# Attention in the macaron kernel: zero-padded V, accumulation of all head groups into one PSUM tile, and the regrouped head order and semaphores that go with it

A Trainium2 kernel in raw Bass, reviewed for correctness before it was run.

## The reference

~~~python
import numpy as np
import jax
import jax.numpy as jnp
def _softmax(x, axis=-1):
    return jax.nn.softmax(x, axis=axis)
def _gelu(x):
    return jax.nn.gelu(x, approximate=True)
def _silu(x):
    return jax.nn.silu(x)
def _sigmoid(x):
    return jax.nn.sigmoid(x)
def _layernorm(x, axis=-1, eps=1e-05):
    m = jnp.mean(x, axis=axis, keepdims=True)
    v = jnp.var(x, axis=axis, keepdims=True)
    return (x - m) / jnp.sqrt(v + eps)
def _scatter_add(tgt, idx, src, axis=0):
    return tgt.at[idx].add(src)
def _segment_sum(src, seg, n):
    return jax.ops.segment_sum(src, seg, n)
kernel_name = 'mk_macaron_d1_jaxref_r8_457fb9'
def setup_inputs(seed: int=0):
    np.random.seed(seed)
    _w = jnp.asarray
    def _L0_attn_setup():
        import jax, jax.numpy as jnp
        import numpy as np
        D_MODEL = 128
        NUM_HEADS = 16
        HEAD_DIM = D_MODEL // NUM_HEADS
        LN_EPS = 1e-05
        def _layernorm(x, gamma, beta):
            mu = jnp.mean(x, axis=-1, keepdims=True)
            var = jnp.mean(jnp.square(x - mu), axis=-1, keepdims=True)
            return (x - mu) * jax.lax.rsqrt(var + LN_EPS) * gamma + beta
        key = jax.random.key(seed)
        ks = jax.random.split(key, 7)
        B, S, D = (2, 256, D_MODEL)
        x = jax.random.normal(ks[0], (B, S, D), dtype=jnp.float32)
        lim1 = 1.0 / np.sqrt(D)
        W1 = jax.random.uniform(ks[1], (D, 4 * D), minval=-lim1, maxval=lim1, dtype=jnp.float32)
        b1 = jax.random.uniform(ks[2], (4 * D,), minval=-lim1, maxval=lim1, dtype=jnp.float32)
        W2 = jax.random.uniform(ks[3], (D, D), minval=-lim1, maxval=lim1, dtype=jnp.float32)
        b2 = jax.random.uniform(ks[4], (D,), minval=-lim1, maxval=lim1, dtype=jnp.float32)
        gamma = jnp.ones((D,), dtype=jnp.float32)
        beta = jnp.zeros((D,), dtype=jnp.float32)
        return {'x': x, 'W1': W1, 'b1': b1, 'W2': W2, 'b2': b2, 'gamma': gamma, 'beta': beta}
    _L0_attn_in = _L0_attn_setup()
    def _L0_ffn_setup():
        import jax, jax.numpy as jnp
        import numpy as np
        D_MODEL = 128
        D_FF = 512
        NUM_EXPERTS = 8
        TOP_K = 2
        B, S = (4, 512)
        key = jax.random.key(seed)
        ks = jax.random.split(key, 7)
        s_dm = 1.0 / np.sqrt(D_MODEL)
        s_ff = 1.0 / np.sqrt(D_FF)
        return {'x': jax.random.normal(ks[0], (B, S, D_MODEL), jnp.float32), 'router_w': jax.random.normal(ks[1], (D_MODEL, NUM_EXPERTS), jnp.float32) * s_dm, 'router_b': jnp.zeros((NUM_EXPERTS,), jnp.float32), 'w1': jax.random.normal(ks[2], (NUM_EXPERTS, D_MODEL, D_FF), jnp.float32) * s_dm, 'b1': jnp.zeros((NUM_EXPERTS, D_FF), jnp.float32), 'w2': jax.random.normal(ks[3], (NUM_EXPERTS, D_FF, D_MODEL), jnp.float32) * s_ff, 'b2': jnp.zeros((NUM_EXPERTS, D_MODEL), jnp.float32)}
    _L0_ffn_in = _L0_ffn_setup()
    _d = {'L0_attn_x': _L0_attn_in['x'], 'L0_attn_W1': _L0_attn_in['W1'], 'L0_attn_b1': _L0_attn_in['b1'], 'L0_attn_W2': _L0_attn_in['W2'], 'L0_attn_b2': _L0_attn_in['b2'], 'L0_attn_gamma': _L0_attn_in['gamma'], 'L0_attn_beta': _L0_attn_in['beta'], 'L0_ffn_router_w': _L0_ffn_in['router_w'], 'L0_ffn_router_b': _L0_ffn_in['router_b'], 'L0_ffn_w1': _L0_ffn_in['w1'], 'L0_ffn_b1': _L0_ffn_in['b1'], 'L0_ffn_w2': _L0_ffn_in['w2'], 'L0_ffn_b2': _L0_ffn_in['b2']}
    _x0 = _d['L0_attn_x']
    _d['L0_attn_x'] = jax.random.normal(jax.random.fold_in(jax.random.key(seed), 1), (8, 256, 128), dtype=_x0.dtype)
    del _x0
    return _d
def reference(L0_attn_x, L0_attn_W1, L0_attn_b1, L0_attn_W2, L0_attn_b2, L0_attn_gamma, L0_attn_beta, L0_ffn_router_w, L0_ffn_router_b, L0_ffn_w1, L0_ffn_b1, L0_ffn_w2, L0_ffn_b2):
    def _L0_attn_ref(x, W1, b1, W2, b2, gamma, beta):
        import jax, jax.numpy as jnp
        import numpy as np
        D_MODEL = 128
        NUM_HEADS = 16
        HEAD_DIM = D_MODEL // NUM_HEADS
        LN_EPS = 1e-05
        def _layernorm(x, gamma, beta):
            mu = jnp.mean(x, axis=-1, keepdims=True)
            var = jnp.mean(jnp.square(x - mu), axis=-1, keepdims=True)
            return (x - mu) * jax.lax.rsqrt(var + LN_EPS) * gamma + beta
        B, S, D = x.shape
        H, Dh = (NUM_HEADS, HEAD_DIM)
        x_proj = jax.nn.silu(x @ W1 + b1)
        u, v, q, k = jnp.split(x_proj, 4, axis=-1)
        qh = q.reshape(B, S, H, Dh)
        kh = k.reshape(B, S, H, Dh)
        vh = v.reshape(B, S, H, Dh)
        scores = jnp.einsum('bqhd,bkhd->bhqk', qh, kh)
        attn = jax.nn.silu(scores) / S
        av = jnp.einsum('bhqk,bkhd->bqhd', attn, vh).reshape(B, S, D)
        y = _layernorm(av * u, gamma, beta) @ W2 + b2
        return y
    def _L0_ffn_ref(x, router_w, router_b, w1, b1, w2, b2):
        import jax, jax.numpy as jnp
        import numpy as np
        D_MODEL = 128
        D_FF = 512
        NUM_EXPERTS = 8
        TOP_K = 2
        B, S = (4, 512)
        Bx, Sx, D = x.shape
        xf = x.reshape(-1, D)
        logits = xf @ router_w + router_b
        top_w, sel = jax.lax.top_k(logits, TOP_K)
        gates = jax.nn.softmax(top_w, axis=-1)
        def body(i, acc):
            h = jax.nn.gelu(xf @ w1[i] + b1[i], approximate=False)
            out_i = h @ w2[i] + b2[i]
            gate_i = jnp.sum(gates * (sel == i), axis=-1, keepdims=True)
            return acc + out_i * gate_i
        out = jax.lax.fori_loop(0, NUM_EXPERTS, body, jnp.zeros_like(xf))
        return out.reshape(Bx, Sx, D)
    x = L0_attn_x
    x = x + 0.5 * _L0_ffn_ref(_layernorm(x, axis=-1), L0_ffn_router_w, L0_ffn_router_b, L0_ffn_w1, L0_ffn_b1, L0_ffn_w2, L0_ffn_b2)
    x = x + _L0_attn_ref(_layernorm(x, axis=-1), L0_attn_W1, L0_attn_b1, L0_attn_W2, L0_attn_b2, L0_attn_gamma, L0_attn_beta)
    x = x + 0.5 * _L0_ffn_ref(_layernorm(x, axis=-1), L0_ffn_router_w, L0_ffn_router_b, L0_ffn_w1, L0_ffn_b1, L0_ffn_w2, L0_ffn_b2)
    return x
_drawn_inputs = setup_inputs
def setup_inputs(seed=0):
    import zlib
    import numpy as np
    out = dict(_drawn_inputs(seed))
    spreads = {'L0_attn_gamma': (1.0, 0.2),
     'L0_attn_beta': (0.0, 0.1),
     'L0_ffn_router_b': (0.0, 0.1),
     'L0_ffn_b1': (0.0, 0.1),
     'L0_ffn_b2': (0.0, 0.1)}
    factors = {}
    for name, (base, spread) in spreads.items():
        noise = np.random.default_rng([zlib.crc32(name.encode()), seed]).standard_normal(out[name].shape)
        drawn = base * np.exp(spread * noise) if base else spread * noise
        out[name] = jnp.asarray(drawn.astype(out[name].dtype))
    for name, factor in factors.items():
        out[name] = (out[name] * factor).astype(out[name].dtype)
    return out
~~~

## The kernel before

This version passed the check below.

Parts that the change does not touch are left out, as marked.

~~~python
from contextlib import ExitStack
import numpy as np
import concourse.bass as bass
from concourse import mybir
F32 = mybir.dt.float32
F32R = mybir.dt.float32r
F16 = mybir.dt.float16
BF16 = mybir.dt.bfloat16
I32 = mybir.dt.int32
U32 = mybir.dt.uint32
ALU = mybir.AluOpType
ACT = mybir.ActivationFunctionType
AX = mybir.AxisListType
P = 128
D = 128
BATCH, SEQ = 8, 256
TOKENS = BATCH * SEQ
TILES = TOKENS // P
TPB = SEQ // P
HEADS, HD = 16, 8
HG = 4
GROUPS = HEADS // HG
REP = 4
EXPERTS, FF = 8, 512
CHUNKS = FF // P
TOPK = 2
SLOT_TILES = 40
MAP_STEP = 8
RING = 4
AHEAD = 5
EPS = 1e-5
RSQRT_SEED = 0x5F3759DF
NEWTON = 3
C_W1, C_W2, C_B1, C_B2 = 0, FF, 2 * FF, 2 * FF + CHUNKS
RECORD = C_B2 + D
class Steps:
    def __init__(self, engine, semaphore):
        self.engine, self.semaphore, self.count, self.turn = engine, semaphore, 0, 0
    def mark(self, instruction):
        instruction.then_inc(self.semaphore, 1)
# ... lines 41 to 48 left out
    def leave(self, turns):
        assert self.count - self.start == self.per_turn, (self.count - self.start, self.per_turn)
        self.count, self.turn = self.start + turns * self.per_turn, 0
def wait(engine, semaphore, value):
    if not isinstance(value, int) or value > 0:
        engine.wait_ge(semaphore, value)
def macaron(nc, x, W1, b1, W2, b2, gamma, beta, router_w, router_b, w1, fb1, w2, fb2, out):
    ctx = ExitStack()
    with ctx:
        def sb(name, shape, dt=F32):
            return ctx.enter_context(nc.sbuf_tensor(name, shape, dt))
        def sem(name):
            return ctx.enter_context(nc.semaphore(name))
        xn_rows = nc.dram_tensor("xn_rows", [TOKENS, D], F32).ap()
        y_rows = nc.dram_tensor("y_rows", [TOPK * TOKENS + SLOT_TILES * P, D], F32).ap()
        ident = sb("ident", [P, P])
        ones = sb("ones", [P, P])
        ones_h = sb("ones_h", [P, P], BF16)
# ... lines 67 to 70 left out
        spare_row = sb("spare_row", [P, SLOT_TILES])
        quarter = sb("quarter", [P, HG])
        ones8 = sb("ones8", [P, EXPERTS])
        records = sb("records", [P, EXPERTS, RECORD])
# ... lines 75 to 88 left out
        X = sb("X", [P, TILES, D])
# ... lines 90 to 94 left out
        LG = sb("LG", [P, TILES, EXPERTS])
# ... lines 96 to 116 left out
        YL = region[:].rearrange("p (t j d) -> p t j d", j=TOPK, d=D)
        A = region[:].rearrange("p (n j q) -> p n j q", j=HG, q=SEQ)
# ... lines 119 to 128 left out
        XG = sb("XG", [P, RING, D])
        XT = sb("XT", [P, RING, P])
        WB = sb("WB", [P, RING, RECORD])
        HT = sb("HT", [P, 2, CHUNKS, P])
        YG = sb("YG", [P, RING, D])
        XTr = HT[:].rearrange("p a c q -> p a (c q)")
        XA = sb("XA", [P, TPB, D])
        xt_hi = sb("xt_hi", [P, SEQ], F32R)
        xt_lo = sb("xt_lo", [P, SEQ], F32R)
        QK = sb("QK", [P, 2, SEQ])
        qk_hi = sb("qk_hi", [P, 2, SEQ], F32R)
        qk_lo = sb("qk_lo", [P, 2, SEQ], F32R)
        uv_pre = sb("uv_pre", [P, TPB, 2 * D])
        U = sb("U", [P, TILES, D])
        XN = U
        VP = sb("VP", [P, 2, TPB, D + 32])
        KS = sb("KS", [P, 2, GROUPS, SEQ], F32R)
        QS = sb("QS", [P, GROUPS, SEQ])
        QM = sb("QM", [P, 2, GROUPS, HG, SEQ], F32R)
        AT = sb("AT", [P, GROUPS, SEQ])
        Z = sb("Z", [P, TPB, D])
        YT = sb("YT", [P, TPB, P])
        zst = sb("zst", [P, TPB, 6])
        z_sum = sb("z_sum", [P, TPB])
        z_diff = sb("z_diff", [P, TPB])
        z_var = sb("z_var", [P, TPB])
        z_half = sb("z_half", [P, TPB])
        z_step = sb("z_step", [P, TPB])
        z_rstd = sb("z_rstd", [P, TPB])
        Y = sb("Y", [P, TPB, D])
        PS = ctx.enter_context(nc.psum_tensor("PS", [P, 8, 512], F32))
        names = """made passed loaded router_in  bias_ps bias_out set_up spread_zero dve_own
            ln_x xn_ready x_t_ps x_t_out logits_ps tops_diff exp_top chosen_made counts_ps
            load_made map_ps src_staged xg_t_ps xt_ready w_staged up_ps gelu_out down_ps y_ready y_loaded
            dst_staged x_out x_final ln_ready xn_attn xa_ready x_biased xt_ps xt_split qk_ps qk_act uv_ps uv_biased uv_act qk_split rep_ps rep_out qm_ready
            s_ps s_act av_ps at_out z_ps z_gated z_centred yt_ps yt_out y_ps y_out stored stored_xn""".split()
        S = {n: sem(n) for n in names}
        gathered = [sem(f"gathered{k}") for k in range(RING)]
# ... lines 167 to 172 left out
        LOADS = 9
        MADE = 16
# ... lines 175 to 177 left out
        OWN_PER_PAIR = 2 * 17
        QTR = TILES // 4
# ... lines 180 to 217 left out
        def _(pool):
            def make(ins):
                ins.then_inc(made, 1)
            make(pool.memset(ident[:], 0.0))
            make(pool.memset(before[:], 1.0))
            make(pool.memset(ones[:], 1.0))
            make(pool.memset(ones_h[:], 1.0))
            make(pool.memset(quarter[:], 1.0))
            make(pool.memset(ones8[:], 1.0))
            make(pool.iota(iota[:], pattern=[[1, P]], base=0, channel_multiplier=0,
                           allow_small_or_imprecise_dtypes=True))
            make(pool.iota(token_id[:], pattern=[[P, TILES]], base=0, channel_multiplier=1,
                           allow_small_or_imprecise_dtypes=True))
            make(pool.iota(rank_of[:], pattern=[[-1, EXPERTS]], base=EXPERTS, channel_multiplier=0,
                           allow_small_or_imprecise_dtypes=True))
            make(pool.iota(spare_row[:], pattern=[[P, SLOT_TILES]], base=TOPK * TOKENS + 1, channel_multiplier=1,
                           allow_small_or_imprecise_dtypes=True))
            make(pool.memset(running[:, 0:1], 0.0))
            pool.wait_ge(made, 11)
            make(pool.affine_select(out=ident[:], in_=ident[:], compare_op=ALU.not_equal, fill=1.0, base=0,
                                    pattern=[[-1, P]], channel_multiplier=1))
            make(pool.affine_select(out=before[:], in_=before[:], compare_op=ALU.is_gt, fill=0.0, base=0,
                                    pattern=[[1, P]], channel_multiplier=-1))
            make(pool.memset(VP[:, :, :, D:D + 32], 0.0))
            make(pool.affine_select(out=quarter[:], in_=quarter[:], compare_op=ALU.is_ge, fill=0.0, base=0,
                                    pattern=[[-32, HG]], channel_multiplier=1))
            pool.wait_ge(made, MADE - 1)
            make(pool.affine_select(out=quarter[:], in_=quarter[:], compare_op=ALU.is_ge, fill=0.0, base=31,
                                    pattern=[[32, HG]], channel_multiplier=-1))
            pool.memset(spread[:].bitcast(F32), 0.0).then_inc(spread_zero, 1)
            pool.wait_ge(loaded, 16 * LOADS)
            pool.tensor_copy(beta_all[:], cols[:, 1:2].to_broadcast([P, P])).then_inc(set_up, 1)
            pool.tensor_scalar(w_out_g[:], w_out[:], cols[:, 0:1], 1.0, ALU.mult, ALU.mult).then_inc(set_up, 1)
            pool.tensor_copy(w_in_hi[:], w_in[:]).then_inc(set_up, 1)
            pool.wait_ge(set_up, 3)
            pool.tensor_tensor(w_in_lo[:], w_in[:], w_in_hi[:].bitcast(F32), ALU.subtract).then_inc(set_up, 1)
            pool.wait_ge(spread_zero, 1)
            pool.wait_ge(made, MADE)
            picks = ident[:].rearrange("p (h d) -> p h d", d=HD)
            for part, copies in enumerate(((0, 1), (2, 3), (0, 2), (1, 3))):
                to = spread[:, part, :, :].rearrange("p g (j r d) -> p (g j) r d", r=REP, d=HD)
                for r in copies:
                    last = pool.tensor_copy(to[:, :, r, :], picks)
            last.then_inc(set_up, 1)
            def ffn(f):
                n0, r0 = f * SLOT_TILES, f * (SLOT_TILES // RING)
                def gather(s, k):
                    pool.wait_ge(S["src_staged"], s + (n0 + 1))
                    pool.sem_inc(S["passed"], 1)
                    pool.indirect_dma_start(XG[:, k, :], None, xn_rows,
                                            bass.IndirectOffsetOnAxis(ap=src_s[k][:], axis=0)).then_inc(gathered[k], 16)
                def scatter(s, k):
                    pool.wait_ge(S["y_ready"], s + (n0 + 1))
                    pool.sem_inc(S["passed"], 1)
                    pool.indirect_dma_start(y_rows, bass.IndirectOffsetOnAxis(ap=dst_s[k][:], axis=0),
                                            YG[:, k, :], None).then_inc(scattered[k], 16)
                def group(g, is_last=False, before_last=False):
                    for k in range(RING):
                        if not is_last and not (before_last and k + AHEAD >= 2 * RING):
                            gather(g * RING + k + AHEAD, (k + AHEAD) % RING)
                        scatter(g * RING + k, k)
# ... lines 279 to 285 left out
                group(SLOT_TILES // RING - 1, is_last=True)
            def masks(b, par):
                for r in range(2):
                    pool.wait_ge(S["rep_out"], b * 4 + (r + 1))
                    if r == 0:
                        wait(pool, S["s_ps"], (b - 1) * 8)
                    pool.sem_inc(S["passed"], 1)
                    for j in range(HG):
                        last = pool.tensor_scalar(QM[:, par, 2 * r:2 * r + 2, j, :], QS[:, 2 * r:2 * r + 2, :],
                                                  quarter[:, j:j + 1], 1.0, ALU.mult, ALU.mult)
                    last.then_inc(S["qm_ready"], 1)
            def prepare(b):
                wait(pool, S["xt_ps"], b)
                pool.sem_inc(S["passed"], 1)
                pool.tensor_copy(XA[:], XN[:, bass.ds(b * TPB, TPB), :]).then_inc(S["xa_ready"], 1)
            ffn(0)
            pool.wait_ge(S["xn_attn"], 1)
# ... lines 303 to 321 left out
        def _(pe):
# ... lines 323 to 342 left out
            def turn_rows(f, c):
                if f == 0:
                    pe.wait_ge(x_in[c], 16)
                else:
                    pe.wait_ge(S["x_final"], 1 if c < 3 else 2)
                wait(pe, S["x_t_out"], 4 * f + c - 1)
                for k in range(QTR):
                    mm = pe.transpose(PS[:, c % 2, k * P:(k + 1) * P], X[:, c * QTR + k, :], ident[:])
                mm.then_inc(S["x_t_ps"], 1)
            def router_products(f, c):
                pe.wait_ge(S["x_t_out"], 4 * f + c + 1)
                for k in range(QTR):
                    t = c * QTR + k
                    mm = pe.matmul(PS[:, 3, t * EXPERTS:(t + 1) * EXPERTS], XTr[:, c % 2, k * P:(k + 1) * P], rw[:],
                                   start=True, stop=True)
                mm.then_inc(S["logits_ps"], 1)
            def ffn(f):
                n0 = f * SLOT_TILES
# ... lines 361 to 375 left out
                for n in range(TOPK * TILES):
                    if n % MAP_STEP == 0:
                        pe.wait_ge(S["load_made"], (TOPK * TILES * f + n) // MAP_STEP + 1)
                    mm = pe.matmul(PS[:, 5, 0:2 * SLOT_TILES], in_tile[:, n, :],
                                   tile_load[:, n, :, :].rearrange("p a s -> p (a s)"),
                                   start=(n == 0), stop=(n == TOPK * TILES - 1))
                mm.then_inc(S["map_ps"], 1)
                keep_warm(12)
                if f == 0:
                    pe.wait_ge(bias_out, 5)
                def turn(s, k, g):
                    pe.wait_ge(gathered[k], (g + (f * SLOT_TILES // RING + 1)) * 16)
                    wait(pe, S["xt_ready"], s + (n0 - 1))
                    pe.transpose(PS[:, k % 2, 0:P], XG[:, k, :], ident[:]).then_inc(S["xg_t_ps"], 1)
                def up(s, k):
                    pe.wait_ge(S["xt_ready"], s + (n0 + 1))
                    pe.wait_ge(S["w_staged"], s + (n0 + 1))
                    wait(pe, S["gelu_out"], (s + (n0 - 1)) * CHUNKS)
                    for c in range(CHUNKS):
                        mm = pe.matmul(PS[:, 2 + k % 2, c * P:(c + 1) * P], WB[:, k, C_W1 + c:C_W1 + FF:CHUNKS],
                                       XT[:, k, :], start=True, stop=True)
                    mm.then_inc(S["up_ps"], 1)
                def down(s, k):
                    wait(pe, S["y_ready"], s + (n0 - 1))
                    for c in range(CHUNKS):
                        pe.wait_ge(S["gelu_out"], (s + n0) * CHUNKS + (c + 1))
                        mm = pe.matmul(PS[:, 4 + k % 2, 0:D], HT[:, k % 2, c, :],
                                       WB[:, k, C_W2 + c * D:C_W2 + (c + 1) * D],
                                       start=(c == 0), stop=(c == CHUNKS - 1))
                    mm.then_inc(S["down_ps"], 1)
                def group(g, is_last):
                    for k in range(RING):
                        if not (is_last and k + 2 >= RING):
                            turn(g * RING + k + 2, (k + 2) % RING, g + (k + 2) // RING)
                        if not (is_last and k + 1 >= RING):
                            up(g * RING + k + 1, (k + 1) % RING)
                        down(g * RING + k, k)
# ... lines 413 to 419 left out
            def project(b, part):
                if part == "turn":
                    pe.wait_ge(S["xa_ready"], b + 1)
                    if isinstance(b, int) and b < 3:
                        wait(pe, S["rep_out"], 4 * (b - 1) + 3)
                    else:
                        pe.wait_ge(S["yt_out"], b - 2)
                    for t in range(TPB):
                        mm = pe.transpose(PS[:, 5, t * P:(t + 1) * P], XA[:, t, :], ident[:])
                    mm.then_inc(S["xt_ps"], 1)
                elif part == "qk":
                    pe.wait_ge(S["xt_split"], b + 1)
                    if isinstance(b, int) and b < 3:
                        wait(pe, S["rep_out"], 4 * b)
                    else:
                        pe.wait_ge(S["y_out"], b - 2)
                    for c in range(2):
                        q = slice((2 + c) * D, (3 + c) * D)
                        for n, (w, m) in enumerate(((w_in_hi, xt_hi), (w_in_hi, xt_lo), (w_in_lo, xt_hi))):
                            mm = pe.matmul(PS[:, 4, c * SEQ:(c + 1) * SEQ], w[:, q], m[:], start=(n == 0), stop=(n == 2))
                    mm.then_inc(S["qk_ps"], 1)
                else:
                    pe.wait_ge(S["rep_out"], b * 4 + 1)
                    wait(pe, S["z_gated"], b * 2 - 2)
                    for t in range(TPB):
                        q = slice(t * P, (t + 1) * P)
                        for n, (m, w) in enumerate(((xt_hi, w_in_hi), (xt_lo, w_in_hi), (xt_hi, w_in_lo))):
                            mm = pe.matmul(PS[:, 4, t * 2 * D:(t + 1) * 2 * D], m[:, q], w[:, 0:2 * D],
                                           start=(n == 0), stop=(n == 2))
                    mm.then_inc(S["uv_ps"], 1)
            def replicate(b, r):
                c, bank = r // 2, (4, 5, 5, 4)[r]
                if r == 0:
                    pe.wait_ge(S["qk_split"], b + 1)
                elif r == 1:
                    wait(pe, S["z_gated"], b * 2 - 3)
                elif r == 2:
                    pe.wait_ge(S["rep_out"], b * 4 + 2)
                else:
                    pe.wait_ge(S["uv_biased"], b + 1)
                for h in range(2):
                    g = 2 * (r % 2) + h
                    pe.matmul(PS[:, bank, h * SEQ:(h + 1) * SEQ], spread[:, 2 * c, g, :], qk_hi[:, c, :],
                              start=True, stop=False)
                    mm = pe.matmul(PS[:, bank, h * SEQ:(h + 1) * SEQ], spread[:, 2 * c + 1, g, :], qk_lo[:, c, :],
                                   start=False, stop=True)
                mm.then_inc(S["rep_ps"], 1)
            def scores(b, par, n):
                g, kt = n // 2, n % 2
                if n % 4 == 0:
                    pe.wait_ge(S["qm_ready"], b * 2 + (n // 4 + 1))
                    pe.wait_ge(S["rep_out"], b * 4 + (n // 4 + 3))
                wait(pe, S["s_act"], b * 8 + (n - 1))
                for h in range(2):
                    mm = pe.matmul(PS[:, 2 * (n % 2) + h, :], KS[:, par, g, kt * P:(kt + 1) * P],
                                   QM[:, par, g, 2 * h:2 * h + 2, :].rearrange("p j q -> p (j q)"),
                                   start=True, stop=True)
                mm.then_inc(S["s_ps"], 1)
            def attend(b, par, g):
                pe.wait_ge(S["uv_act"], b + 1)
                if g % 2 == 0:
                    wait(pe, S["at_out"], b * 2 + (g // 2 - 1))
                pe.wait_ge(S["s_act"], b * 8 + (2 * g + 2))
                for kt in range(TPB):
                    for j in range(HG):
                        h = (HG * g + j) * HD
                        mm = pe.matmul(PS[32 * j:32 * j + 32, 6 + g // 2, (g % 2) * SEQ:(g % 2 + 1) * SEQ],
                                       VP[:, par, kt, h:h + 32], A[:, (2 * g + kt) % 4, j, :],
                                       start=(kt == 0), stop=(kt == TPB - 1), tile_position=(0, 32 * j))
                mm.then_inc(S["av_ps"], 1)
            def back(b, t):
                if t == 0:
                    pe.wait_ge(S["at_out"], b * 2 + 2)
                if isinstance(b, int) and b >= BATCH - 2:
                    pe.wait_ge(S["y_out" if t else "yt_out"], b)
                elif t == 0:
                    pe.wait_ge(S["xt_split"], b + 3)
                else:
                    pe.wait_ge(S["rep_out"], b * 4 + 9)
                for g in range(GROUPS):
                    mm = pe.transpose(PS[:, 5 - t, g * P:(g + 1) * P], AT[:, g, t * P:(t + 1) * P], ident[:])
                mm.then_inc(S["z_ps"], 1)
            def output(b, part):
                if part == "turn":
                    pe.wait_ge(S["z_centred"], b + 1)
                    if not isinstance(b, int) or b < BATCH - 2:
                        pe.wait_ge(S["rep_out"], b * 4 + 11)
                    for t in range(TPB):
                        mm = pe.transpose(PS[:, 5, t * P:(t + 1) * P], Z[:, t, :], ident[:])
                    mm.then_inc(S["yt_ps"], 1)
                else:
                    pe.wait_ge(S["yt_out"], b + 1)
                    if not isinstance(b, int) or b < BATCH - 2:
                        pe.wait_ge(S["rep_out"], b * 4 + 12)
                    for t in range(TPB):
                        mm = pe.matmul(PS[:, 4, t * D:(t + 1) * D], YT[:, t, :], w_out_g[:], start=True, stop=True)
                    mm.then_inc(S["y_ps"], 1)
            def step(b, par, older=True, newer=2):
                scores(b, par, 0)
                scores(b, par, 1)
                if older:
                    attend(b - 1, 1 - par, 3)
                scores(b, par, 2)
                if newer:
                    replicate(b + 1, 0)
                attend(b, par, 0)
                if older:
                    back(b - 1, 0)
                scores(b, par, 3)
                if older:
                    back(b - 1, 1)
                if newer:
                    replicate(b + 1, 1)
                scores(b, par, 4)
                if newer:
                    project(b + 1, "uv")
                attend(b, par, 1)
                if newer:
                    replicate(b + 1, 2)
                scores(b, par, 5)
                if newer:
                    replicate(b + 1, 3)
                if older:
                    output(b - 1, "turn")
                scores(b, par, 6)
                if newer > 1:
                    project(b + 2, "turn")
                attend(b, par, 2)
                if older:
                    output(b - 1, "out")
                scores(b, par, 7)
                if newer > 1:
                    project(b + 2, "qk")
            def attention():
# ... lines 554 to 567 left out
                project(1, "qk")
                step(0, 0, older=False)
                step(1, 1)
                with pe.Fori(1, BATCH // 2 - 1) as i:
                    step(i * 2, 0)
                    step(i * 2 + 1, 1)
                step(BATCH - 2, 0, newer=1)
                step(BATCH - 1, 1, newer=0)
                b = BATCH - 1
                attend(b, 1, 3)
                pe.wait_ge(S["s_act"], 8 * BATCH)
                turn_rows(1, 0)
                back(b, 0)
                back(b, 1)
                turn_rows(1, 1)
                router_products(1, 0)
                turn_rows(1, 2)
                output(b, "turn")
                router_products(1, 1)
                output(b, "out")
                router_products(1, 2)
            ffn(0)
            attention()
            ffn(1)
        @block.scalar
        def _(act):
# ... lines 594 to 598 left out
            def ffn(f):
                n0 = f * SLOT_TILES
                for c in range(4):
                    act.wait_ge(S["x_t_ps"], 4 * f + c + 1)
                    wait(act, S["logits_ps"], 4 * f + c - 1)
                    act.copy(XTr[:, c % 2, :], PS[:, c % 2, :]).then_inc(S["x_t_out"], 1)
                def copy_biases():
# ... lines 606 to 622 left out
                def gelu(s, k):
                    wait(act, S["down_ps"], s + (n0 - 1))
                    act.wait_ge(S["up_ps"], s + (n0 + 1))
                    for c in range(CHUNKS):
# ... lines 627 to 633 left out
            def silu_scores(b, n):
                act.wait_ge(S["s_ps"], b * 8 + (n + 1))
                if n % 2 == 0:
                    wait(act, S["av_ps"], b * 4 + (n // 2 - 1))
                act.activation(A[:, n % 4, :, :].rearrange("p j q -> p (j q)"),
                               PS[:, 2 * (n % 2):2 * (n % 2) + 2, :].rearrange("p a q -> p (a q)"),
                               ACT.Silu).then_inc(S["s_act"], 1)
            def silu_qk(b):
                act.wait_ge(S["qk_ps"], b + 1)
                wait(act, S["qk_split"], b)
                for c in range(2):
                    a = act.activation(QK[:, c, :], PS[:, 4, c * SEQ:(c + 1) * SEQ], ACT.Silu, bias=cols[:, 4 + c:5 + c])
                a.then_inc(S["qk_act"], 1)
            def silu_uv(b, par):
                act.wait_ge(S["uv_biased"], b + 1)
                wait(act, S["av_ps"], (b - 1) * 4)
                act.activation(U[:, bass.ds(b * TPB, TPB), :], uv_pre[:, :, 0:D], ACT.Silu)
                act.activation(VP[:, par, :, 0:D], uv_pre[:, :, D:2 * D], ACT.Silu).then_inc(S["uv_act"], 1)
            def copy_keys(b, par, r):
                act.wait_ge(S["rep_ps"], b * 4 + (r + 1))
                wait(act, S["s_ps"], (b - 1) * 8)
                act.copy(KS[:, par, 2 * (r - 2):2 * (r - 1), :],
                         PS[:, 7 - r, :].rearrange("p (g q) -> p g q", g=2)).then_inc(S["rep_out"], 1)
            def step(b, par, newer=2):
                for n in range(5):
                    silu_scores(b, n)
                if newer:
                    copy_keys(b + 1, 1 - par, 2)
                silu_scores(b, 5)
                if newer:
                    copy_keys(b + 1, 1 - par, 3)
                silu_scores(b, 6)
                if newer:
                    silu_uv(b + 1, 1 - par)
                silu_scores(b, 7)
                if newer > 1:
# ... lines 670 to 677 left out
            step(1, 1)
            with act.Fori(1, BATCH // 2 - 1) as i:
                step(i * 2, 0)
                step(i * 2 + 1, 1)
            step(BATCH - 2, 0, newer=1)
            step(BATCH - 1, 1, newer=0)
            ffn(1)
        @block.vector
        def _(dve):
# ... lines 687 to 711 left out
            def ffn(f):
# ... lines 713 to 768 left out
                N = TOPK * TILES
# ... lines 770 to 800 left out
                def stage_src(s, k):
                    wait(dve, S["xg_t_ps"], s + (n0 - 3))
                    dve.tensor_copy(src_s[k][:], src_row[:, bass.ds(s, 1)]).then_inc(S["src_staged"], 1)
                def stage_weights(s, k):
                    wait(dve, S["y_ready"], s + (n0 - 3))
                    e = dve.value_load(tile_expert[0:1, bass.ds(s, 1)], min_val=0, max_val=EXPERTS - 1)
                    dve.tensor_copy(WB[:, k, :], records[:, bass.ds(e, 1), :].rearrange("p a r -> p (a r)")
                                    ).then_inc(S["w_staged"], 1)
                def evacuate_x(s, k):
                    dve.wait_ge(S["xg_t_ps"], s + (n0 + 1))
                    wait(dve, S["up_ps"], s + (n0 - 3))
                    dve.tensor_copy(XT[:, k, :], PS[:, k % 2, 0:P]).then_inc(S["xt_ready"], 1)
                def evacuate_y(s, k, g):
                    wait(dve, scattered[k], (g + f * (SLOT_TILES // RING)) * 16)
                    dve.tensor_copy(dst_s[k][:], dst_row[:, bass.ds(s, 1)]).then_inc(S["dst_staged"], 1)
                    dve.wait_ge(S["down_ps"], s + (n0 + 1))
                    dve.wait_ge(S["w_staged"], s + (n0 + 1))
# ... lines 818 to 866 left out
            def split_x(b):
                dve.wait_ge(S["xt_ps"], b + 1)
                wait(dve, S["uv_ps"], b)
                link(dve.tensor_copy(xt_hi[:], PS[:, 5, 0:SEQ]))
                dve.tensor_tensor(xt_lo[:], PS[:, 5, 0:SEQ], xt_hi[:].bitcast(F32), ALU.subtract).then_inc(S["xt_split"], 1)
            def split_qk_high(b):
                dve.wait_ge(S["qk_act"], b + 1)
                wait(dve, S["rep_ps"], b * 4)
                own.mark(dve.tensor_copy(qk_hi[:], QK[:]))
            def split_qk_low(b):
                own.settle()
                dve.tensor_tensor(qk_lo[:], QK[:], qk_hi[:].bitcast(F32), ALU.subtract).then_inc(S["qk_split"], 1)
            def bias_uv(b):
                dve.wait_ge(S["uv_ps"], b + 1)
                wait(dve, S["uv_act"], b)
                dve.tensor_tensor(uv_pre[:], PS[:, 4, :].rearrange("p (t d) -> p t d", t=TPB),
                                  uvb_all[:].unsqueeze(1).to_broadcast([P, TPB, 2 * D]), ALU.add).then_inc(S["uv_biased"], 1)
            def copy_queries(b, r):
                dve.wait_ge(S["rep_ps"], b * 4 + (r + 1))
                wait(dve, S["qm_ready"], b * 2 + (r - 1))
                dve.tensor_copy(QS[:, 2 * r:2 * r + 2, :], PS[:, 4 + r, :].rearrange("p (g q) -> p g q", g=2)
                                ).then_inc(S["rep_out"], 1)
            def copy_heads(b, h):
                dve.wait_ge(S["av_ps"], b * 4 + (2 * h + 2))
                wait(dve, S["z_ps"], b * 2)
                dve.tensor_copy(AT[:, 2 * h:2 * h + 2, :], PS[:, 6 + h, :].rearrange("p (g q) -> p g q", g=2)
                                ).then_inc(S["at_out"], 1)
            def gate(b, t):
                dve.wait_ge(S["z_ps"], b * 2 + (t + 1))
                if t == 0:
                    wait(dve, S["yt_ps"], b)
                heads = PS[:, 5 - t, :].rearrange("p (h r) -> p h r", r=32)[:, :, 0:HD]
                u = U[:, bass.ds(b * TPB + t, 1), :].rearrange("p a (h r) -> p (a h) r", r=HD)
                dve.scalar_tensor_tensor(out=Z[:, t, :].rearrange("p (h r) -> p h r", r=HD), in0=heads,
                                         scalar=0.5 / SEQ, in1=u, op0=ALU.mult, op1=ALU.mult).then_inc(S["z_gated"], 1)
            def z_stats(b):
                dve.wait_ge(S["z_gated"], b * 2 + 2)
                for t in range(TPB):
                    n = dve.bn_stats(zst[:, t, :], Z[:, t, :])
                own.mark(n)
            def z_sums():
                own.settle()
                dve.tensor_tensor(z_diff[:], zst[:, :, 1], zst[:, :, 4], ALU.subtract)
                dve.tensor_tensor(z_var[:], zst[:, :, 2], zst[:, :, 5], ALU.add)
                own.mark(dve.tensor_tensor(z_sum[:], zst[:, :, 1], zst[:, :, 4], ALU.add))
            def z_centre():
# ... lines 913 to 936 left out
            def copy_yt(b):
                dve.wait_ge(S["yt_ps"], b + 1)
                wait(dve, S["y_ps"], b)
                dve.tensor_copy(YT[:], PS[:, 5, 0:SEQ].rearrange("p (t d) -> p t d", t=TPB)).then_inc(S["yt_out"], 1)
            def copy_y(b):
                dve.wait_ge(S["y_ps"], b + 1)
                dve.tensor_copy(Y[:], PS[:, 4, 0:TPB * D].rearrange("p (t d) -> p t d", t=TPB)).then_inc(S["y_out"], 1)
            def add_y(b):
                own.settle()
                dve.wait_ge(S["y_out"], b + 1)
                dve.wait_ge(S["x_biased"], 1)
                for t in range(TPB):
                    xt = X[:, bass.ds(b * TPB + t, 1), :].rearrange("p a d -> p (a d)")
                    n = dve.scalar_tensor_tensor(out=xt, in0=Y[:, t, :], scalar=z_rstd[:, t:t + 1], in1=xt,
                                                 op0=ALU.mult, op1=ALU.add)
                own.mark(n)
            def step(b, older=True, newer=2, root=True):
                if older:
                    copy_heads(b - 1, 1)
                if root:
                    root_square()
                if newer:
                    copy_queries(b + 1, 0)
                if root:
                    root_scale()
                if older:
                    gate(b - 1, 0)
                if root:
                    root_refine()
                if older:
                    gate(b - 1, 1)
                if root:
                    root_square()
                if older:
                    z_stats(b - 1)
                if newer:
                    copy_queries(b + 1, 1)
                if root:
                    root_scale()
                if older:
                    z_sums()
                if root:
                    root_refine()
                if root:
                    root_square()
                if newer:
                    bias_uv(b + 1)
                if older:
                    z_centre()
                if root:
                    root_scale()
                copy_heads(b, 0)
                if older:
                    z_variance()
                if root:
                    root_refine()
                if older:
                    copy_yt(b - 1)
                if newer > 1:
                    split_x(b + 2)
                if root:
                    add_y(b - 2)
                if older:
                    root_seed()
                    copy_y(b - 1)
# ... lines 1002 to 1009 left out
            def attention():
# ... lines 1011 to 1020 left out
                split_qk_low(1)
                step(0, older=False, root=False)
                step(1, root=False)
                with dve.Fori(0, BATCH // 2 - 2) as i:
                    own.enter(i, OWN_PER_PAIR)
                    step(i * 2 + 2)
                    step(i * 2 + 3)
                own.leave(BATCH // 2 - 2)
                step(BATCH - 2, newer=1)
                step(BATCH - 1, newer=0)
                b = BATCH - 1
                own.settle()
                dve.sem_inc(S["x_final"], 1)
                copy_heads(b, 1)
                gate(b, 0)
                gate(b, 1)
                z_stats(b)
                z_sums()
                z_centre()
                z_variance()
                copy_yt(b)
                root()
                add_y(b - 1)
                root_seed()
                for n in range(NEWTON):
# ... lines 1046 to 1063 left out
INPUTS = ["L0_attn_x", "L0_attn_W1", "L0_attn_b1", "L0_attn_W2", "L0_attn_b2", "L0_attn_gamma", "L0_attn_beta",
          "L0_ffn_router_w", "L0_ffn_router_b", "L0_ffn_w1", "L0_ffn_b1", "L0_ffn_w2", "L0_ffn_b2"]
def kernel(**inputs):
# ... lines 1067 to 1070 left out
    for name in INPUTS:
# ... lines 1072 to 1075 left out
        args.append(nc.dram_tensor(f"in_{name}", a.shape, mybir.dt.from_np(a.dtype), kind="ExternalInput").ap())
    args.append(nc.dram_tensor("out", (TOKENS, D), F32, kind="ExternalOutput").ap())
# ... lines 1078 to 1081 left out
~~~

## The change

The change lets all sixteen heads' attention outputs land in one [128, 256] PSUM tile in natural feature order. V is stored in zero-padded 32-column windows, so each head group adds only its own eight rows, and the groups accumulate in bank 6. The copy to `AT` then shrinks to a quarter, two transposes into bank 7 replace eight, and one `gate` per batch replaces two. Banks 4 and 5 no longer carry the transposed heads, so several waits on `z_gated` go away.

~~~diff
--- before.py
+++ after.py
@@ -27,8 +27,9 @@
 SLOT_TILES = 40
 MAP_STEP = 8
 RING = 4
 AHEAD = 5
+V_STEP = HG * 32 + HD
 EPS = 1e-5
 RSQRT_SEED = 0x5F3759DF
 NEWTON = 3
 C_W1, C_W2, C_B1, C_B2 = 0, FF, 2 * FF, 2 * FF + CHUNKS
@@ -140,13 +141,13 @@
         qk_lo = sb("qk_lo", [P, 2, SEQ], F32R)
         uv_pre = sb("uv_pre", [P, TPB, 2 * D])
         U = sb("U", [P, TILES, D])
         XN = U
-        VP = sb("VP", [P, 2, TPB, D + 32])
+        VP = sb("VP", [P, 2, TPB, GROUPS * V_STEP])
         KS = sb("KS", [P, 2, GROUPS, SEQ], F32R)
         QS = sb("QS", [P, GROUPS, SEQ])
         QM = sb("QM", [P, 2, GROUPS, HG, SEQ], F32R)
-        AT = sb("AT", [P, GROUPS, SEQ])
+        AT = sb("AT", [P, SEQ])
         Z = sb("Z", [P, TPB, D])
         YT = sb("YT", [P, TPB, P])
         zst = sb("zst", [P, TPB, 6])
         z_sum = sb("z_sum", [P, TPB])
@@ -237,9 +238,9 @@
             make(pool.affine_select(out=ident[:], in_=ident[:], compare_op=ALU.not_equal, fill=1.0, base=0,
                                     pattern=[[-1, P]], channel_multiplier=1))
             make(pool.affine_select(out=before[:], in_=before[:], compare_op=ALU.is_gt, fill=0.0, base=0,
                                     pattern=[[1, P]], channel_multiplier=-1))
-            make(pool.memset(VP[:, :, :, D:D + 32], 0.0))
+            make(pool.memset(VP[:], 0.0))
             make(pool.affine_select(out=quarter[:], in_=quarter[:], compare_op=ALU.is_ge, fill=0.0, base=0,
                                     pattern=[[-32, HG]], channel_multiplier=1))
             pool.wait_ge(made, MADE - 1)
             make(pool.affine_select(out=quarter[:], in_=quarter[:], compare_op=ALU.is_ge, fill=0.0, base=31,
@@ -252,13 +253,13 @@
             pool.wait_ge(set_up, 3)
             pool.tensor_tensor(w_in_lo[:], w_in[:], w_in_hi[:].bitcast(F32), ALU.subtract).then_inc(set_up, 1)
             pool.wait_ge(spread_zero, 1)
             pool.wait_ge(made, MADE)
-            picks = ident[:].rearrange("p (h d) -> p h d", d=HD)
+            picks = ident[:].rearrange("p (j g d) -> p g j d", g=GROUPS, d=HD)
             for part, copies in enumerate(((0, 1), (2, 3), (0, 2), (1, 3))):
-                to = spread[:, part, :, :].rearrange("p g (j r d) -> p (g j) r d", r=REP, d=HD)
+                to = spread[:, part, :, :].rearrange("p g (j r d) -> p g j r d", r=REP, d=HD)
                 for r in copies:
-                    last = pool.tensor_copy(to[:, :, r, :], picks)
+                    last = pool.tensor_copy(to[:, :, :, r, :], picks)
             last.then_inc(set_up, 1)
             def ffn(f):
                 n0, r0 = f * SLOT_TILES, f * (SLOT_TILES // RING)
                 def gather(s, k):
@@ -439,9 +440,8 @@
                             mm = pe.matmul(PS[:, 4, c * SEQ:(c + 1) * SEQ], w[:, q], m[:], start=(n == 0), stop=(n == 2))
                     mm.then_inc(S["qk_ps"], 1)
                 else:
                     pe.wait_ge(S["rep_out"], b * 4 + 1)
-                    wait(pe, S["z_gated"], b * 2 - 2)
                     for t in range(TPB):
                         q = slice(t * P, (t + 1) * P)
                         for n, (m, w) in enumerate(((xt_hi, w_in_hi), (xt_lo, w_in_hi), (xt_hi, w_in_lo))):
                             mm = pe.matmul(PS[:, 4, t * 2 * D:(t + 1) * 2 * D], m[:, q], w[:, 0:2 * D],
@@ -450,10 +450,8 @@
             def replicate(b, r):
                 c, bank = r // 2, (4, 5, 5, 4)[r]
                 if r == 0:
                     pe.wait_ge(S["qk_split"], b + 1)
-                elif r == 1:
-                    wait(pe, S["z_gated"], b * 2 - 3)
                 elif r == 2:
                     pe.wait_ge(S["rep_out"], b * 4 + 2)
                 else:
                     pe.wait_ge(S["uv_biased"], b + 1)
@@ -475,43 +473,42 @@
                                    QM[:, par, g, 2 * h:2 * h + 2, :].rearrange("p j q -> p (j q)"),
                                    start=True, stop=True)
                 mm.then_inc(S["s_ps"], 1)
             def attend(b, par, g):
-                pe.wait_ge(S["uv_act"], b + 1)
-                if g % 2 == 0:
-                    wait(pe, S["at_out"], b * 2 + (g // 2 - 1))
+                if g == 0:
+                    pe.wait_ge(S["uv_act"], b + 1)
+                    wait(pe, S["at_out"], b)
                 pe.wait_ge(S["s_act"], b * 8 + (2 * g + 2))
                 for kt in range(TPB):
                     for j in range(HG):
-                        h = (HG * g + j) * HD
-                        mm = pe.matmul(PS[32 * j:32 * j + 32, 6 + g // 2, (g % 2) * SEQ:(g % 2 + 1) * SEQ],
+                        h = (HG * g + j) * 32
+                        mm = pe.matmul(PS[32 * j:32 * j + 32, 6, 0:SEQ],
                                        VP[:, par, kt, h:h + 32], A[:, (2 * g + kt) % 4, j, :],
-                                       start=(kt == 0), stop=(kt == TPB - 1), tile_position=(0, 32 * j))
+                                       start=(g == 0 and kt == 0), stop=(g == GROUPS - 1 and kt == TPB - 1),
+                                       tile_position=(0, 32 * j))
                 mm.then_inc(S["av_ps"], 1)
-            def back(b, t):
-                if t == 0:
-                    pe.wait_ge(S["at_out"], b * 2 + 2)
-                if isinstance(b, int) and b >= BATCH - 2:
-                    pe.wait_ge(S["y_out" if t else "yt_out"], b)
-                elif t == 0:
-                    pe.wait_ge(S["xt_split"], b + 3)
-                else:
-                    pe.wait_ge(S["rep_out"], b * 4 + 9)
-                for g in range(GROUPS):
-                    mm = pe.transpose(PS[:, 5 - t, g * P:(g + 1) * P], AT[:, g, t * P:(t + 1) * P], ident[:])
+            def back(b):
+                pe.wait_ge(S["at_out"], b + 1)
+                wait(pe, S["z_gated"], b)
+                for t in range(TPB):
+                    mm = pe.transpose(PS[:, 7, t * P:(t + 1) * P], AT[:, t * P:(t + 1) * P], ident[:])
                 mm.then_inc(S["z_ps"], 1)
             def output(b, part):
                 if part == "turn":
                     pe.wait_ge(S["z_centred"], b + 1)
                     if not isinstance(b, int) or b < BATCH - 2:
                         pe.wait_ge(S["rep_out"], b * 4 + 11)
+                    else:
+                        pe.wait_ge(S["yt_out"], b)
                     for t in range(TPB):
                         mm = pe.transpose(PS[:, 5, t * P:(t + 1) * P], Z[:, t, :], ident[:])
                     mm.then_inc(S["yt_ps"], 1)
                 else:
                     pe.wait_ge(S["yt_out"], b + 1)
                     if not isinstance(b, int) or b < BATCH - 2:
                         pe.wait_ge(S["rep_out"], b * 4 + 12)
+                    else:
+                        pe.wait_ge(S["y_out"], b)
                     for t in range(TPB):
                         mm = pe.matmul(PS[:, 4, t * D:(t + 1) * D], YT[:, t, :], w_out_g[:], start=True, stop=True)
                     mm.then_inc(S["y_ps"], 1)
             def step(b, par, older=True, newer=2):
@@ -523,12 +520,10 @@
                 if newer:
                     replicate(b + 1, 0)
                 attend(b, par, 0)
                 if older:
-                    back(b - 1, 0)
+                    back(b - 1)
                 scores(b, par, 3)
-                if older:
-                    back(b - 1, 1)
                 if newer:
                     replicate(b + 1, 1)
                 scores(b, par, 4)
                 if newer:
@@ -576,10 +571,9 @@
                 b = BATCH - 1
                 attend(b, 1, 3)
                 pe.wait_ge(S["s_act"], 8 * BATCH)
                 turn_rows(1, 0)
-                back(b, 0)
-                back(b, 1)
+                back(b)
                 turn_rows(1, 1)
                 router_products(1, 0)
                 turn_rows(1, 2)
                 output(b, "turn")
@@ -647,9 +641,13 @@
             def silu_uv(b, par):
                 act.wait_ge(S["uv_biased"], b + 1)
                 wait(act, S["av_ps"], (b - 1) * 4)
                 act.activation(U[:, bass.ds(b * TPB, TPB), :], uv_pre[:, :, 0:D], ACT.Silu)
-                act.activation(VP[:, par, :, 0:D], uv_pre[:, :, D:2 * D], ACT.Silu).then_inc(S["uv_act"], 1)
+                for t in range(TPB):
+                    to = VP[:, par, t, :].rearrange("p (g s) -> p g s", s=V_STEP)[:, :, 0:HG * 32]
+                    a = act.activation(to.rearrange("p g (j r) -> p g j r", r=32)[:, :, :, 0:HD],
+                                       uv_pre[:, t, D:2 * D].rearrange("p (j g r) -> p g j r", j=HG, r=HD), ACT.Silu)
+                a.then_inc(S["uv_act"], 1)
             def copy_keys(b, par, r):
                 act.wait_ge(S["rep_ps"], b * 4 + (r + 1))
                 wait(act, S["s_ps"], (b - 1) * 8)
                 act.copy(KS[:, par, 2 * (r - 2):2 * (r - 1), :],
@@ -885,23 +883,20 @@
                 dve.wait_ge(S["rep_ps"], b * 4 + (r + 1))
                 wait(dve, S["qm_ready"], b * 2 + (r - 1))
                 dve.tensor_copy(QS[:, 2 * r:2 * r + 2, :], PS[:, 4 + r, :].rearrange("p (g q) -> p g q", g=2)
                                 ).then_inc(S["rep_out"], 1)
-            def copy_heads(b, h):
-                dve.wait_ge(S["av_ps"], b * 4 + (2 * h + 2))
-                wait(dve, S["z_ps"], b * 2)
-                dve.tensor_copy(AT[:, 2 * h:2 * h + 2, :], PS[:, 6 + h, :].rearrange("p (g q) -> p g q", g=2)
-                                ).then_inc(S["at_out"], 1)
-            def gate(b, t):
-                dve.wait_ge(S["z_ps"], b * 2 + (t + 1))
-                if t == 0:
-                    wait(dve, S["yt_ps"], b)
-                heads = PS[:, 5 - t, :].rearrange("p (h r) -> p h r", r=32)[:, :, 0:HD]
-                u = U[:, bass.ds(b * TPB + t, 1), :].rearrange("p a (h r) -> p (a h) r", r=HD)
-                dve.scalar_tensor_tensor(out=Z[:, t, :].rearrange("p (h r) -> p h r", r=HD), in0=heads,
-                                         scalar=0.5 / SEQ, in1=u, op0=ALU.mult, op1=ALU.mult).then_inc(S["z_gated"], 1)
+            def copy_heads(b):
+                dve.wait_ge(S["av_ps"], b * 4 + 4)
+                wait(dve, S["z_ps"], b)
+                dve.tensor_copy(AT[:], PS[:, 6, 0:SEQ]).then_inc(S["at_out"], 1)
+            def gate(b):
+                dve.wait_ge(S["z_ps"], b + 1)
+                wait(dve, S["yt_ps"], b)
+                dve.scalar_tensor_tensor(out=Z[:], in0=PS[:, 7, 0:TPB * D].rearrange("p (t d) -> p t d", t=TPB),
+                                         scalar=0.5 / SEQ, in1=U[:, bass.ds(b * TPB, TPB), :],
+                                         op0=ALU.mult, op1=ALU.mult).then_inc(S["z_gated"], 1)
             def z_stats(b):
-                dve.wait_ge(S["z_gated"], b * 2 + 2)
+                dve.wait_ge(S["z_gated"], b + 1)
                 for t in range(TPB):
                     n = dve.bn_stats(zst[:, t, :], Z[:, t, :])
                 own.mark(n)
             def z_sums():
@@ -951,21 +946,19 @@
                                                  op0=ALU.mult, op1=ALU.add)
                 own.mark(n)
             def step(b, older=True, newer=2, root=True):
                 if older:
-                    copy_heads(b - 1, 1)
+                    copy_heads(b - 1)
                 if root:
                     root_square()
                 if newer:
                     copy_queries(b + 1, 0)
                 if root:
                     root_scale()
                 if older:
-                    gate(b - 1, 0)
+                    gate(b - 1)
                 if root:
                     root_refine()
-                if older:
-                    gate(b - 1, 1)
                 if root:
                     root_square()
                 if older:
                     z_stats(b - 1)
@@ -984,9 +977,8 @@
                 if older:
                     z_centre()
                 if root:
                     root_scale()
-                copy_heads(b, 0)
                 if older:
                     z_variance()
                 if root:
                     root_refine()
@@ -1030,11 +1022,10 @@
                 step(BATCH - 1, newer=0)
                 b = BATCH - 1
                 own.settle()
                 dve.sem_inc(S["x_final"], 1)
-                copy_heads(b, 1)
-                gate(b, 0)
-                gate(b, 1)
+                copy_heads(b)
+                gate(b)
                 z_stats(b)
                 z_sums()
                 z_centre()
                 z_variance()
~~~

## The check

The check is the build for the chip, then a run in the instruction-level simulator with its race detector on. The run must end, and the outputs must be finite and agree with the reference within bounds. The ways it can end:

A. it passes
B. a data race: two accesses to the same memory (SBUF, PSUM or DRAM) that nothing orders, a PSUM bank conflict among them
C. a semaphore race: a wait that different increments can meet, or an increment or clear that is not ordered with a wait and can change what the wait sees
D. deadlock or hang: instructions wait on each other for ever, whether the build finds the cycle, the simulator stops, or the run times out
E. NaN or inf turns up in an output or on the way
F. wrong values: finite, but they differ from the reference by more than the check allows
G. a read of memory that was never written or still holds another tile's data, or an access out of bounds
H. the build refuses the kernel: no space, an operand or instruction that the hardware rules do not allow, or a check of the builder such as low-precision accumulation
I. the chip stops the program with an error

## The review, before the run

**Layout.** `silu_uv` writes V of head (j, g) at 136g + 32j + r, which equals 32(4g + j) + 8g + r. `attend` reads the window `h = (HG * g + j) * 32`, so the values sit in columns 8g..8g+7. No other head falls in that window, because 8g + r is at most 31. The last window ends at 512, inside 544. The output row is 32j + 8g + r, the natural index of head 4j + g. `uv_pre` is read as `(j g r)` and `picks` as `(j g d)`, so scores and V use the same head order. `back` and `gate` then need no reordering against `U`.

**Initialisation.** `make(pool.memset(VP[:], 0.0))` now covers bytes that ScalarE later writes. It is increment 14 of `made`, and Pool passes `pool.wait_ge(made, MADE - 1)` before any `set_up` increment. The projections need the weights that `set_up` guards, so `uv_ps`, `uv_biased` and `silu_uv` follow the memset. The PE's own wait on `set_up` is not shown, but the old kernel needed it too.

**Bank 6.** Each quadrant gets eight matmuls, with start only at g = 0, kt = 0. The Trainium skill's PSUM page makes the cleared region bank × quadrant, so the four j groups do not disturb each other. The old code already interleaved four quadrants this way. `attend(b, 0)` waits `at_out` ≥ b, meaning `copy_heads(b-1)` has read the bank. `copy_heads(b)` waits `av_ps` ≥ 4b + 4. All 128 partitions are written.

**Bank 7, AT and Z.** `back(b)` waits `at_out` ≥ b + 1 and `z_gated` ≥ b, so `gate(b-1)` has left bank 7. `copy_heads(b)` waits `z_ps` ≥ b, so the transposes have finished with `AT`. `gate(b)` waits `yt_ps` ≥ b before overwriting `Z`. Its read of `U` is ordered through `uv_act`, which the PE now awaits at g = 0 only; program order covers the later groups.

**Banks 4 and 5 after the removed waits.**
- `replicate(b+1, 0)`, bank 4: `qk_split` follows ScalarE's read of the q/k products.
- `uv`, bank 4: `rep_out` ≥ 4(b+1) + 1 is `copy_queries(b+1, 0)`.
- `replicate(b+1, 1)`, bank 5: the last reader is `split_x(b+1)`, and `project(b+1, "qk")` already waited on `xt_split`.
- `replicate` 2 and 3 keep their `rep_out` and `uv_biased` waits.
- `output(6)` and `output(7)` have no newer batch, so they now wait `yt_out` ≥ b and `y_out` ≥ b, which `back` used to do. For b = 6 these are `copy_yt(5)` and `copy_y(5)`, the last readers of the two banks.

**Progress.** In step b the PE issues `attend(b-1, 3)` before `attend(b, 0)`. `copy_heads(b-1)` opens VectorE's step b and needs only `av_ps` 4b and `z_ps` b-1, both issued earlier. VectorE's step b-1 needs nothing later than the end of PE step b-1. `gate(b-1)` comes after `copy_queries(b+1, 0)`, and `back(b-1)` does not depend on that copy. The tail closes with `at_out` 8 and `z_gated` 7. `copy_heads` and `gate` never marked `own`, so `OWN_PER_PAIR` holds.

**Transition to the second FFN.** `output(7, "turn")` waits on `z_centred`, which follows the last reads of banks 6 and 7. Later PE writes there are safe.

**Buffers across parities.** `silu_uv(b+1)` waits `av_ps` ≥ 4b, so `attend(b-1)` has finished with the same half of `VP`.

**Operands.** The new V activation and the `spread` copy have three free dimensions, with matching shapes of 4, 4 and 8. This is legal within the 4-D operand layout.

**Least trust.** SBUF space deserves the least trust. `VP` grows by 6144 bytes per partition and `AT` shrinks by 3072, a net gain of 3 KiB in a kernel whose visible buffers already sum to about 150 KB. Some allocations are not shown. Unseen waits on the renumbered `z_gated`, `z_ps` or `at_out` would be the other gap.

A 86%, B 3%, C 1%, D 3%, E 0.5%, F 2%, G 0.5%, H 3.5%, I 0.5%

Forecast: A

## The result

The version deadlocked.

~~~text
DeadlockException: Deadlock detected!
simulate(): machine quiescent with 47 timeline(s) still parked — deadlock:
  core 0 I-1130: parked on DeviceAcquire { device: Engine { engine: PE, component: WAIT_STAGE }, role: OTHER, parts: DeviceParts { mask: 65535, mode: 0 } }
  core 0 I-1130: parked on SemWait { wait: SyncWait { sync_type: semaphore, id: 141, ant_name: Some("uv_biased"), wait_mode: sem_ge_imm, wait_value: Some(1), wait_reg: None }, receive_overhead_ns: 29 }
  core 0 I-1131: parked on DeviceAcquire { device: Engine { engine: PE, component: WAIT_STAGE }, role: OTHER, parts: DeviceParts { mask: 65535, mode: 0 } }
  core 0 I-1132: parked on DeviceAcquire { device: Engine { engine: PE, component: WAIT_STAGE }, role: OTHER, parts: DeviceParts { mask: 65535, mode: 0 } }
  core 0 I-1133: parked on DeviceAcquire { device: Engine { engine: PE, component: WAIT_STAGE }, role: OTHER, parts: DeviceParts { mask: 65535, mode: 0 } }
  core 0 I-1135: parked on DeviceAcquire { device: Engine { engine: PE, component: WAIT_STAGE }, role: OTHER, parts: DeviceParts { mask: 65535, mode: 0 } }
  core 0 I-1136: parked on DeviceAcquire { device: Engine { engine: PE, component: WAIT_STAGE }, role: OTHER, parts: DeviceParts { mask: 65535, mode: 0 } }
  core 0 I-1137: parked on DeviceAcquire { device: Engine { engine: PE, component: WAIT_STAGE }, role: OTHER, parts: DeviceParts { mask: 65535, mode: 0 } }
  core 0 I-1138: parked on DeviceAcquire { device: Engine { engine: PE, component: WAIT_STAGE }, role: OTHER, parts: DeviceParts { mask: 65535, mode: 0 } }
  core 0 I-1150: parked on Device
~~~

## The repair

A later version passed the same check. Against the failing version:

~~~diff
--- before.py
+++ after.py
@@ -447,19 +447,19 @@
                             mm = pe.matmul(PS[:, 4, t * 2 * D:(t + 1) * 2 * D], m[:, q], w[:, 0:2 * D],
                                            start=(n == 0), stop=(n == 2))
                     mm.then_inc(S["uv_ps"], 1)
             def replicate(b, r):
                 c, bank = r // 2, (4, 5, 5, 4)[r]
                 if r == 0:
                     pe.wait_ge(S["qk_split"], b + 1)
                 elif r == 2:
                     pe.wait_ge(S["rep_out"], b * 4 + 2)
-                else:
+                elif r == 3:
                     pe.wait_ge(S["uv_biased"], b + 1)
                 for h in range(2):
                     g = 2 * (r % 2) + h
                     pe.matmul(PS[:, bank, h * SEQ:(h + 1) * SEQ], spread[:, 2 * c, g, :], qk_hi[:, c, :],
                               start=True, stop=False)
                     mm = pe.matmul(PS[:, bank, h * SEQ:(h + 1) * SEQ], spread[:, 2 * c + 1, g, :], qk_lo[:, c, :],
                                    start=False, stop=True)
                 mm.then_inc(S["rep_ps"], 1)
             def scores(b, par, n):
~~~

## Why

The fault is in `replicate`. The old chain gave each `r` its own branch, and r = 3 was reached through the final `else`:

`elif r == 1:` / `wait(pe, S["z_gated"], b * 2 - 3)`
`elif r == 2:` / `pe.wait_ge(S["rep_out"], b * 4 + 2)`
`else:` / `pe.wait_ge(S["uv_biased"], b + 1)`

The change deletes the r = 1 branch because bank 5 no longer holds transposed heads. That does not leave r = 1 without a wait. It now falls into the `else` and waits for `uv_biased` ≥ b + 1.

The PE's order in `step` shows why this wait cannot be met. `replicate(b + 1, 1)` comes first, then `scores(b, par, 4)`, then `project(b + 1, "uv")`.

`uv_biased` for batch b + 1 comes from `bias_uv(b + 1)` on VectorE. That function first waits `dve.wait_ge(S["uv_ps"], b + 1)`, called with b + 1 in place of b. `uv_ps` is incremented by `project(b + 1, "uv")`, which stands behind the waiting `replicate` in the same PE stream. The PE therefore waits for VectorE, and VectorE waits for an instruction the PE has not reached.

VectorE's order closes a second loop. `copy_queries(b + 1, 1)` stands before `bias_uv(b + 1)` and needs `rep_ps` ≥ (b + 1) * 4 + 2, which `replicate(b + 1, 1)` itself would raise.

The tool's message fits. PE instruction I-1130 is parked on `uv_biased` with `wait_value: Some(1)`. Since the wait is b + 1, the batch is 0. `step` calls `replicate` only with b + 1 ≥ 1, so this call is in the opening of the PE's `attention()`, whose lines are left out. The other parked lines that can be read are PE instructions wanting the PE's `WAIT_STAGE`, which fits a queue behind I-1130.

In the printed PE code only `replicate` waits on `uv_biased`, and after the change r = 1 and r = 3 both do. The message does not tell them apart. The repair does: it turns `else:` into `elif r == 3:`, leaves the r = 3 wait as it was, and the check passes.

The repair is a cure. With r = 1 out of the branch, the PE reaches `project(b, "uv")`, `bias_uv(b)` runs, and r = 3 gets its increment. No ordering is lost:
- In bank 5 the last reader before `replicate(b, 1)` is `split_x(b)`. The PE already awaited it through `pe.wait_ge(S["xt_split"], b + 1)` in the `qk` part.
- The operands `qk_hi` and `qk_lo` are covered by `qk_split`, awaited at r = 0.

The repaired version passed with the race detector on.

The rest of the change (the padded `VP`, the accumulation in bank 6, the single `AT` copy, bank 7, the merged `gate`) stays in the repaired version and has no part in the fault.

Two things are not settled. The order of calls in the left-out opening is not printed, so which of the two loops closed for batch 0 cannot be read off. Had the opening got through, the printed `step(0, ...)` would stop the same way at `uv_biased` ≥ 2; this was not run.

## On a chip

Yes, it would hang on a chip: the awaited increment depends on a matmul that stands later in the same PE stream. The Trainium skill's PSUM page says that matmuls start and complete in program order, and its page on debugging hangs lists an unsatisfiable set of semaphore waits among the causes; the kernel was not run on a chip.

## The review in hindsight

The step that went wrong is in the list of banks 4 and 5, where r = 1 was treated as having no wait of its own. The line "`replicate` 2 and 3 keep their `rep_out` and `uv_biased` waits" is true, but r = 1 now takes the `uv_biased` wait too. The review took the deletion of the `elif r == 1:` branch for the deletion of a wait. It never evaluated the remaining chain for r = 1. The diff prints that chain as `if r == 0`, `elif r == 2`, `else`, and r = 1 lands in the `else`.

With that seen, `step` was enough: `replicate(b + 1, 1)` is issued before `project(b + 1, "uv")`, and `bias_uv` waits for `uv_ps`.

The paragraph on progress followed `copy_heads`, `gate` and `back`, and left out `uv_biased`, whose set of waiters the change had silently enlarged. The review's argument that bank 5 needs no wait at r = 1 was right, and it is what makes the repair sound.

## What to carry to other kernels

When a change deletes one branch of an `if`/`elif`/`else` chain that selects waits, evaluate the new chain for every value of the selector. A deleted branch hands its case to the next branch that matches, here the `else`, so a removed wait can turn into a different one. For each wait a call newly gets, find the instruction that raises the semaphore to the awaited value and walk back through its own waits and those of the instructions before it on its engine. If that walk reaches something issued later on the waiting engine, the kernel hangs.
